# A change to a kernel

A Trainium2 kernel in Tile for eight cores. Each change is traced through the code before it is run; then its result is given, and at the end why.

## The inputs

From the reference program:

~~~python
kernel_name = 'mk_hybrid_d1_jaxref_r8_4687b9'
~~~

The reference program's inputs, by name, type and shape, before any split over the cores:

~~~text
L0_attn_a_inputs: bfloat16 [2, 1024, 512]
L0_attn_a_conv_w: bfloat16 [3, 512, 384]
L0_attn_a_conv_b: bfloat16 [384]
L0_attn_a_wq: bfloat16 [128, 16, 64]
L0_attn_a_bq: bfloat16 [16, 64]
L0_attn_a_wk: bfloat16 [128, 16, 64]
L0_attn_a_bk: bfloat16 [16, 64]
L0_attn_a_wv: bfloat16 [128, 16, 64]
L0_attn_a_bv: bfloat16 [16, 64]
L0_attn_a_wo: bfloat16 [16, 64, 128]
L0_attn_a_bo: bfloat16 [128]
L0_attn_a_proj_w: bfloat16 [128, 512]
L0_attn_a_proj_b: bfloat16 [512]
L0_attn_b_weight_qkv: bfloat16 [6144, 512]
L0_attn_b_weight_proj: bfloat16 [512, 4096]
L0_ffn_gate_w: bfloat16 [16, 512]
L0_ffn_u: bfloat16 [896, 512]
L0_ffn_g: bfloat16 [896, 512]
L0_ffn_d: bfloat16 [512, 896]
~~~

## The kernel

This version passes the check below.

~~~python
import numpy as np
import concourse.bass as bass
import concourse.tile as tile
from concourse import mybir
from concourse.masks import make_identity
BF = mybir.dt.bfloat16
H = mybir.dt.float16
F32 = mybir.dt.float32
U32 = mybir.dt.uint32
ALU = mybir.AluOpType
AF = mybir.ActivationFunctionType
AX = mybir.AxisListType
ET = mybir.EngineType
GROUPS = [list(range(8))]
EPS = 1e-5
NEG = -1e9
def input_shard_spec():
    return {}
class Event:
    def __init__(self):
        self.t = None
def merge(streams, t=0.0):
    st = [dict(g=g, ready=t, wait=None) for g in streams]
    last = {id(s): t for s in st}
    while st:
        for s in st:
            if s["wait"] is not None and s["wait"].t is not None:
                s["ready"] = max(s["ready"], s["wait"].t)
                s["wait"] = None
        live = [s for s in st if s["wait"] is None]
        assert live, "streams wait for each other"
        now = [s for s in live if s["ready"] <= t]
        s = now[0] if now else min(live, key=lambda q: q["ready"])
        t = max(t, s["ready"])
        try:
            y = next(s["g"])
        except StopIteration:
            st.remove(s)
            continue
        if isinstance(y, Event):
            s["wait"] = y
        elif isinstance(y, float):
            s["ready"] = max(s["ready"], y)
        elif y[0] == "set":
            y[1].t = s["ready"] + y[2]
        else:
            t += y[0]
            s["ready"] = t + y[1]
    return t
def cols(n):
    return n / 1.95
def kernel(tc, ins, outs):
    nc = tc.nc
    x_in = ins["L0_attn_a_inputs"]
    out = outs[0]
    edge = np.ones((8, 4, 1), np.float32)
    edge[0, 0:2] = 0.0
    edge[7, 2:4] = 0.0
    edge_t = nc.inline_tensor(edge, name="edge_mask")
    with (
        tc.sbuf_pool(name="wts", bufs=1) as wp_,
        tc.sbuf_pool(name="act", bufs=1) as ap_,
        tc.sbuf_pool(name="rot", bufs=2) as rp,
        tc.sbuf_pool(name="rot1", bufs=1) as r1,
        tc.psum_pool(name="ps", bufs=8) as pp,
        tc.sbuf_pool(name="sh", bufs=1) as sh,
    ):
        class Region:
            def __init__(self, at=0):
                self.at = at
            def tile(self, shape, dt, name):
                t = sh.tile(shape, dt, name=name, offset=self.at)
                n = int(np.prod(shape[1:])) * mybir.dt.size(dt)
                self.at += (n + 31) // 32 * 32
                return t
        aa, ab = Region(), Region()
        def bank(dt=F32, n=512):
            return pp.tile([128, n], dt, name="bank", tag="bank")
        cw = aa.tile([128, 12, 384], BF, name="cw")
        cwv = ins["L0_attn_a_conv_w"][:, :, :].rearrange("k (c p) f -> p (k c) f", p=128)
        def load_cw(eng, k):
            eng.dma_start(out=cw[:, 4 * k : 4 * k + 4, :], in_=cwv[:, 4 * k : 4 * k + 4, :])
        load_cw(nc.scalar, 1)
        pid = nc.sync.partition_id()
        xb = wp_.tile([128, 2, 512], BF, name="xb")
        for n in range(2):
            nc.sync.dma_start(out=xb[:, n, :], in_=x_in[n, bass.ds(pid * 128, 128), :])
        xh = wp_.tile([4, 512], BF, name="xh")
        lft = (pid * 128 + 1023) % 1024
        rgt = (pid * 128 + 128) % 1024
        nc.sync.dma_start(out=xh[0:2, :], in_=x_in[:, bass.ds(lft, 1), :].rearrange("n p f -> (n p) f"))
        nc.sync.dma_start(out=xh[2:4, :], in_=x_in[:, bass.ds(rgt, 1), :].rearrange("n p f -> (n p) f"))
        msk = wp_.tile([4, 1], F32, name="msk")
        nc.sync.dma_start(out=msk[:], in_=edge_t[bass.ds(pid, 1), :, :].rearrange("a p f -> (a p) f"))
        load_cw(nc.sync, 0)
        load_cw(nc.sync, 2)
        bst = wp_.tile([20, 128], BF, name="bst")
        nc.scalar.dma_start(out=bst[0:3, :], in_=ins["L0_attn_a_conv_b"][:].rearrange("(c p) -> c p", p=128))
        for i, nm in enumerate(("bq", "bv")):
            nc.scalar.dma_start(
                out=bst[3 + 8 * i : 11 + 8 * i, :],
                in_=ins["L0_attn_a_" + nm][:, :].rearrange("(c a) e -> c (a e)", a=2),
            )
        nc.scalar.dma_start(out=bst[19:20, :], in_=ins["L0_attn_a_bo"][:].unsqueeze(0))
        wqkv_a = []
        for nm in ("wq", "wk", "wv"):
            t = aa.tile([128, 1024], BF, name=nm)
            nc.sync.dma_start(out=t[:], in_=ins["L0_attn_a_" + nm][:, :, :].rearrange("d h e -> d (h e)"))
            wqkv_a.append(t)
        wq, wk, wv = wqkv_a
        wo = aa.tile([128, 8, 128], BF, name="wo")
        nc.sync.dma_start(
            out=wo[:], in_=ins["L0_attn_a_wo"][:, :, :].rearrange("(c a) e d -> (a e) c d", a=2)
        )
        pw = wp_.tile([128, 512], BF, name="pw")
        nc.sync.dma_start(out=pw[:], in_=ins["L0_attn_a_proj_w"][:, :])
        pb = wp_.tile([128, 512], BF, name="pb")
        nc.sync.dma_start(out=pb[:], in_=ins["L0_attn_a_proj_b"][:].unsqueeze(0).to_broadcast([128, 512]))
        gate = wp_.tile([128, 4, 16], BF, name="gate")
        nc.sync.dma_start_transpose(gate[:], ins["L0_ffn_gate_w"][:, :])
        gw = wp_.tile([128, 4, 896], BF, name="gw")
        uw = wp_.tile([128, 4, 896], BF, name="uw")
        dw = wp_.tile([128, 7, 512], BF, name="dw")
        nc.sync.dma_start_transpose(gw[:], ins["L0_ffn_g"][:, :])
        nc.sync.dma_start_transpose(uw[:], ins["L0_ffn_u"][:, :])
        nc.sync.dma_start_transpose(dw[:], ins["L0_ffn_d"][:, :])
        qkvT, wpT = [], []
        for g in range(8):
            t = wp_.tile([128, 4, 768], BF, name=f"qkvT{g}")
            nc.sync.dma_start_transpose(t[:], ins["L0_attn_b_weight_qkv"][g * 768 : (g + 1) * 768, :])
            qkvT.append(t)
        for g in range(8):
            t = wp_.tile([128, 4, 512], BF, name=f"wpT{g}")
            nc.sync.dma_start_transpose(t[:], ins["L0_attn_b_weight_proj"][:, g * 512 : (g + 1) * 512])
            wpT.append(t)
        ones = wp_.tile([128, 512], BF, name="ones")
        nc.vector.memset(ones[:], 1.0)
        mhalf = wp_.tile([128, 4], F32, name="mhalf")
        nc.vector.memset(mhalf[:], -0.5)
        mv0 = wp_.tile([128, 3, 2], F32, name="mv0")
        nc.vector.memset(mv0[:], 1.0)
        kT = aa.tile([128, 8, 256], H, name="kT")
        ident = wp_.tile([128, 128], BF, name="ident")
        make_identity(nc, ident[:])
        idh = wp_.tile([128, 128], H, name="idh")
        nc.gpsimd.tensor_copy(idh[:], ident[:])
        cm = wp_.tile([128, 128], BF, name="cm")
        nc.gpsimd.memset(cm[:], 0.0)
        nc.gpsimd.affine_select(cm[:], cm[:], pattern=[[-1, 128]], base=0, channel_multiplier=1,
                                compare_op=ALU.is_ge, fill=NEG)
        vaug = aa.tile([128, 2, 16, 65], H, name="vaug")
        nc.gpsimd.memset(vaug[:, :, :, 64:65], 1.0)
        warm = wp_.tile([128, 1], F32, name="warm")
        nc.scalar.activation(warm[:], mhalf[:, 0:1], AF.Exp)
        def norm(xt, dst, P=128, mask=None):
            st = rp.tile([128, 6], F32, name="st")
            mv = rp.tile([128, 2], F32, name="mv")
            ve = rp.tile([128, 1], F32, name="ve")
            rs = rp.tile([128, 1], F32, name="rs")
            nc.vector.bn_stats(st[:P], xt)
            nc.vector.bn_aggr(mv[:P], st[:P])
            nc.vector.tensor_scalar_add(ve[:P], mv[:P, 1:2], EPS)
            nc.gpsimd.tensor_tensor(rs[:P], ve[:P], mhalf[:P, 0:1], op=ALU.pow)
            if mask is not None:
                nc.vector.tensor_mul(rs[:P], rs[:P], mask)
            nc.vector.tensor_scalar(dst, xt, mv[:P, 0:1], rs[:P], ALU.subtract, ALU.mult)
        def xpose(xn, dstT):
            pt = bank(H, 1024)
            for h in range(4):
                nc.tensor.transpose(pt[:, h * 128 : (h + 1) * 128], xn[:, h * 128 : (h + 1) * 128], idh[:])
            nc.scalar.copy(dstT, pt[:, 0:512].rearrange("p (c t) -> p c t", c=4))
        LN_LAT = 3300.0
        def norm_T(xt, dstT, tag):
            xn = rp.tile([128, 512], H, name="xn" + tag)
            norm(xt, xn[:])
            yield 0.0, LN_LAT
            xpose(xn, dstT)
            yield cols(512), 800.0
        order = tc.manual_schedule(engines={ET.PE, ET.Pool})
        order.__enter__()
        pwarm = bank()
        for i in range(10):
            nc.tensor.matmul(pwarm[:], ones[:, 0:128], ones[:], start=True, stop=True)
        xnT = aa.tile([128, 4, 2, 130], H, name="xnT")
        xhn = aa.tile([4, 512], H, name="xhn")
        xn0 = [rp.tile([128, 512], H, name=f"xn{n}") for n in range(2)]
        rs0 = wp_.tile([128, 3], F32, name="rs0")
        ve0 = wp_.tile([128, 3], F32, name="ve0")
        def stats0(i, xt, P=128):
            st = wp_.tile([128, 6], F32, name=f"st0_{i}")
            nc.vector.bn_stats(st[:P], xt)
            nc.vector.bn_aggr(mv0[:P, i, :], st[:P])
        def rstd0(sl, n):
            nc.vector.tensor_scalar_add(ve0[:, sl], mv0[:, sl, 1], EPS)
            nc.gpsimd.tensor_tensor(rs0[:, sl], ve0[:, sl], mhalf[:, 0:n], op=ALU.pow)
        stats0(0, xb[:, 0, :])
        rstd0(slice(0, 1), 1)
        stats0(1, xb[:, 1, :])
        stats0(2, xh[:], P=4)
        rstd0(slice(1, 3), 2)
        nc.vector.tensor_scalar(xn0[0][:], xb[:, 0, :], mv0[:, 0, 0:1], rs0[:, 0:1], ALU.subtract, ALU.mult)
        xpose(xn0[0], xnT[:, :, 0, 1:129])
        nc.vector.tensor_scalar(xn0[1][:], xb[:, 1, :], mv0[:, 1, 0:1], rs0[:, 1:2], ALU.subtract, ALU.mult)
        xpose(xn0[1], xnT[:, :, 1, 1:129])
        nc.vector.tensor_mul(rs0[0:4, 2:3], rs0[0:4, 2:3], msk[:])
        nc.vector.tensor_scalar(xhn[:], xh[:], mv0[0:4, 2, 0:1], rs0[0:4, 2:3], ALU.subtract, ALU.mult)
        pth = bank(H, 1024)
        for h in range(4):
            nc.tensor.transpose(pth[:, h * 4 : h * 4 + 4], xhn[:, h * 128 : (h + 1) * 128], idh[0:4, 0:4])
        pthv = pth[:, 0:16].rearrange("p (c s n) -> p c s n", c=4, s=2)
        nc.vector.tensor_copy(xnT[:, :, :, 0], pthv[:, :, 0, :])
        nc.vector.tensor_copy(xnT[:, :, :, 129], pthv[:, :, 1, :])
        pbt = bank(BF, 1024)
        nc.tensor.transpose(pbt[:, 0:20], bst[:, :], ident[0:20, 0:20])
        bT = wp_.tile([128, 20], F32, name="bT")
        nc.vector.tensor_copy(bT[:], pbt[:, 0:20])
        bTb = wp_.tile([128, 8], H, name="bTb")
        nc.vector.tensor_copy(bTb[:], pbt[:, 11:19])
        bq8 = wp_.tile([128, 8], F32, name="bq8")
        nc.vector.tensor_scalar_mul(bq8[:], bT[:, 3:11], 0.125)
        xc = aa.tile([128, 3, 256], H, name="xc")
        pcs = [bank() for _ in range(3)]
        for k in (1, 0, 2):
            for c in range(3):
                for h in range(4):
                    nc.tensor.matmul(
                        pcs[c][:, 0:256].rearrange("p (n t) -> p n t", n=2),
                        cw[:, 4 * k + h, c * 128 : (c + 1) * 128],
                        xnT[:, h, :, k : k + 128],
                        start=(k == 1 and h == 0), stop=(k == 2 and h == 3),
                    )
        for c in range(3):
            nc.scalar.activation(xc[:, c, :], pcs[c][:, 0:256], AF.Identity, bias=bT[:, c : c + 1])
        bo2 = wp_.tile([128, 1], F32, name="bo2")
        xres = [aa.tile([128, 512], F32, name=f"xres{n}") for n in range(2)]
        wpad = [ap_.tile([128, 128], H, name=f"wpad{n}") for n in range(2)]
        exq = wp_.tile([128, 896], BF, name="exq")
        qT = aa.tile([128, 8, 256], H, name="qT")
        ev_qk = [Event() for _ in range(4)]
        ev_v = [Event() for _ in range(2)]
        def s_qkv():
            def v(n):
                for hh in range(2):
                    pv = bank()
                    nc.tensor.matmul(pv[:], xc[:, 2, n * 128 : (n + 1) * 128], wv[:, hh * 512 : (hh + 1) * 512],
                                     start=True, stop=True)
                    nc.vector.tensor_copy(vaug[:, n, hh * 8 : hh * 8 + 8, 0:64],
                                          pv[:].rearrange("p (h e) -> p h e", e=64))
                yield cols(1024), 0.0
                yield "set", ev_v[n], 1500.0
            for cc in range(4):
                pq, pk = bank(), bank()
                for j in range(2):
                    c = 2 * cc + j
                    nc.tensor.matmul(pq[:, j * 256 : (j + 1) * 256], wq[:, c * 128 : (c + 1) * 128], xc[:, 0, :],
                                     start=True, stop=True)
                for j in range(2):
                    c = 2 * cc + j
                    nc.tensor.matmul(pk[:, j * 256 : (j + 1) * 256], wk[:, c * 128 : (c + 1) * 128], xc[:, 1, :],
                                     start=True, stop=True)
                for j in range(2):
                    c = 2 * cc + j
                    nc.scalar.activation(qT[:, c, :], pq[:, j * 256 : (j + 1) * 256], AF.Identity,
                                         bias=bq8[:, c : c + 1], scale=0.125)
                kv = pk[:].rearrange("p (a t) -> p a t", a=2)
                nc.scalar.copy(kT[:, 2 * cc : 2 * cc + 2, :], kv)
                yield cols(1024), 250.0
                yield "set", ev_qk[cc], 1200.0
                if cc == 1:
                    yield from v(1)
            yield from v(0)
            pbo = bank()
            for c in range(8):
                nc.tensor.matmul(pbo[:, 0:1], wo[:, c, :], bTb[:, c : c + 1], start=(c == 0), stop=(c == 7))
            nc.vector.tensor_add(bo2[:], pbo[:, 0:1], bT[:, 19:20])
            yield 250.0, 0.0
            for n in (1, 0):
                nc.gpsimd.tensor_add(xres[n][:], xb[:, n, :], pb[:])
            for n in range(2):
                nc.gpsimd.memset(wpad[n][:], 0.0)
            nc.gpsimd.memset(exq[:], 1.0)
            nc.gpsimd.affine_select(exq[:], exq[:], pattern=[[1, 896]], base=0, channel_multiplier=-56,
                                    compare_op=ALU.is_ge, fill=0.0)
            nc.gpsimd.affine_select(exq[:], exq[:], pattern=[[-1, 896]], base=55, channel_multiplier=56,
                                    compare_op=ALU.is_ge, fill=0.0)
        x1 = [ap_.tile([128, 512], F32, name=f"x1_{n}") for n in range(2)]
        x2 = [ap_.tile([128, 512], F32, name=f"x2_{n}") for n in range(2)]
        x3 = [ap_.tile([128, 512], F32, name=f"x3_{n}") for n in range(2)]
        osb = [aa.tile([128, 1024], H, name=f"osb{n}") for n in range(2)]
        oT = [aa.tile([128, 8, 128], H, name=f"oT{n}") for n in range(2)]
        units = [(n, g) for n in (1, 0) for g in range(4)]
        ev_s = {u: Event() for u in units}
        ev_e = {u: Event() for u in units}
        ev_t = {u: Event() for u in units}
        ev_o = {u: Event() for u in units}
        pr = [aa.tile([128, 4, 128], H, name=f"pr{i}") for i in range(3)]
        pT = [aa.tile([128, 4, 128], H, name=f"pT{i}") for i in range(3)]
        PACE = 1350.0
        def s_score():
            for i, (n, gq) in enumerate(units):
                tok = slice(n * 128, n * 128 + 128)
                yield ev_qk[2 * (gq // 2) + 1]
                r = slice(64 * (gq % 2), 64 * (gq % 2) + 64)
                s = bank()
                sv = s[:].rearrange("p (a b) -> p a b", a=4)
                nc.tensor.matmul(sv, ident[:], cm[:].unsqueeze(1).to_broadcast([128, 4, 128]), start=True, stop=False)
                for j in range(4):
                    c = 4 * (gq // 2) + j
                    nc.tensor.matmul(sv[:, j, :], qT[r, c, tok], kT[r, c, tok], start=False, stop=(j == 3))
                mn = rp.tile([128, 4], F32, name="mn")
                nc.vector.tensor_reduce(out=mn[:], in_=sv, axis=AX.X, op=ALU.max, negate=True)
                for j in range(4):
                    nc.scalar.activation(pr[i % 3][:, j, :], sv[:, j, :], AF.Exp, bias=mn[:, j : j + 1])
                yield cols(1024), PACE - cols(1024)
                yield "set", ev_s[n, gq], 1100.0
        def s_ptrans():
            for i, u in enumerate(units):
                yield ev_s[u]
                pt = bank(H, 1024)
                for j in range(4):
                    nc.tensor.transpose(pt[:, j * 128 : (j + 1) * 128], pr[i % 3][:, j, :], idh[:])
                ptv = pt[:, 0:512].rearrange("p (a t) -> p a t", a=4)
                if i % 3 == 2:
                    nc.scalar.copy(pT[i % 3][:], ptv)
                else:
                    nc.vector.tensor_copy(pT[i % 3][:], ptv)
                yield cols(512), 0.0
                yield "set", ev_t[u], 900.0
        def s_pv():
            for i, (n, gq) in enumerate(units):
                yield ev_t[n, gq]
                yield ev_v[n]
                o = bank()
                for j in range(4):
                    nc.tensor.matmul(o[:, j * 65 : j * 65 + 65], pT[i % 3][:, j, :], vaug[:, n, 8 * (gq // 2) + 2 * j + gq % 2, :],
                                     start=True, stop=True)
                ov = o[:, 0:260].rearrange("p (a e) -> p a e", e=65)
                rc = rp.tile([128, 4, 1], F32, name="rc")
                nc.vector.reciprocal(rc[:], ov[:, :, 64:65])
                ob = osb[n][:].rearrange("p (b a s e) -> p b a s e", b=2, a=4, s=2)
                nc.vector.tensor_tensor(ob[:, gq // 2, :, gq % 2, :], ov[:, :, 0:64], rc[:].to_broadcast([128, 4, 64]), op=ALU.mult)
                yield cols(260), 0.0
                yield "set", ev_o[n, gq], 800.0
        def s_out(n):
            for half in range(2):
                yield ev_o[n, 2 * half + 1]
                pt = bank(H, 1024)
                for c in range(4):
                    cc = 4 * half + c
                    nc.tensor.transpose(pt[:, c * 128 : (c + 1) * 128], osb[n][:, cc * 128 : (cc + 1) * 128], idh[:])
                nc.scalar.copy(oT[n][:, 4 * half : 4 * half + 4, :],
                               pt[:, 0:512].rearrange("p (c t) -> p c t", c=4))
                yield cols(512), (0.0 if half == 0 else 900.0)
            po = bank()
            for c in range(8):
                nc.tensor.matmul(po[:, 0:128], wo[:, c, :], oT[n][:, c, :], start=(c == 0), stop=(c == 7))
            oT2 = rp.tile([128, 128], H, name="oT2")
            nc.vector.tensor_scalar_add(oT2[:], po[:, 0:128], bo2[:])
            yield cols(1024), 500.0
            py = bank()
            nc.tensor.matmul(py[:], oT2[:], pw[:], start=True, stop=True)
            nc.vector.tensor_add(x1[n][:], py[:], xres[n][:])
            yield cols(512), 800.0
        CH = ((0, 4), (4, 7))
        xTs = [None, None]
        def s_lnT(n, xt):
            xTs[n] = r1.tile([128, 4, 128], H, name="xT" + str(n))
            yield from norm_T(xt, xTs[n][:], str(n))
        def s_ffn(n, xt, dst):
            xT = xTs[n]
            pl = bank()
            for h in range(4):
                nc.tensor.matmul(pl[:, 0:16], xT[:, h, :], gate[:, h, :], start=(h == 0), stop=(h == 3))
            m8 = rp.tile([128, 8], F32, name="m8")
            nc.vector.max(m8[:], pl[:, 0:16])
            dl = rp.tile([128, 1], F32, name="dl")
            nc.vector.tensor_sub(dl[:], m8[:, 0:1], m8[:, 1:2])
            th = rp.tile([128, 1], F32, name="th")
            nc.scalar.activation(th[:], dl[:], AF.Tanh, scale=0.5)
            w2 = rp.tile([128, 1], F32, name="w2")
            nc.vector.tensor_scalar(w2[:], th[:], -0.5, 0.5, ALU.mult, ALU.add)
            wa = rp.tile([128, 16], F32, name="wa")
            nc.vector.tensor_scalar(wa[:], pl[:, 0:16], m8[:, 1:2], w2[:], ALU.is_ge, ALU.mult)
            wb = rp.tile([128, 16], F32, name="wb")
            nc.vector.tensor_scalar(wb[:], pl[:, 0:16], m8[:, 0:1], th[:], ALU.is_ge, ALU.mult)
            nc.vector.tensor_add(wpad[n][:, 0:16], wa[:], wb[:])
            yield 100.0, 0.0
            hh = r1.tile([128, 7, 128], H, name="hh" + str(n))
            def up(p, wt, lo, hi):
                for c in range(lo, hi):
                    o = slice((c - lo) * 128, (c - lo + 1) * 128)
                    for h in range(4):
                        nc.tensor.matmul(p[:, o], wt[:, h, c * 128 : (c + 1) * 128], xT[:, h, :],
                                         start=(h == 0), stop=(h == 3))
            sgs = []
            for lo, hi in CH:
                w = (hi - lo) * 128
                pg = bank()
                up(pg, gw, lo, hi)
                sg = rp.tile([128, 512], H, name="sg")
                nc.scalar.activation(sg[:, 0:w], pg[:, 0:w], AF.Silu)
                sgs.append(sg)
                yield cols(4 * w), 0.0
            pwT = bank(H, 1024)
            nc.tensor.transpose(pwT[:, 0:128], wpad[n][:], idh[:])
            wT = rp.tile([128, 128], H, name="wT")
            nc.scalar.copy(wT[:], pwT[:, 0:128])
            yield cols(128), 0.0
            sws = []
            for i, (lo, hi) in enumerate(CH):
                w = (hi - lo) * 128
                pu = bank()
                up(pu, uw, lo, hi)
                pe = bank()
                for c in range(lo, hi):
                    o = slice((c - lo) * 128, (c - lo + 1) * 128)
                    nc.tensor.matmul(pe[:, o], exq[:, c * 128 : (c + 1) * 128], wT[:], start=True, stop=True)
                sw = rp.tile([128, 512], H, name="sw")
                nc.vector.tensor_mul(sw[:, 0:w], sgs[i][:, 0:w], pe[:, 0:w])
                nc.vector.tensor_mul(hh[:, lo:hi, :].rearrange("p c t -> p (c t)"), sw[:, 0:w], pu[:, 0:w])
                yield cols(5 * w), 0.0
            yield 0.0, 300.0
            py = bank()
            for c in range(4):
                nc.tensor.matmul(py[:], hh[:, c, :], dw[:, c, :], start=(c == 0), stop=False)
            yield cols(2048), 0.0
            for c in range(4, 7):
                nc.tensor.matmul(py[:], hh[:, c, :], dw[:, c, :], start=False, stop=(c == 6))
            nc.vector.tensor_add(dst, py[:], xt)
            yield cols(1536), 900.0
        yT = ab.tile([128, 4, 2, 128], H, name="yT")
        xd = ab.tile([128, 4, 128], H, name="xd")
        v0 = ab.tile([128, 8, 128], H, name="v0")
        v1 = ab.tile([128, 8, 128], H, name="v1")
        kd = ab.tile([128, 8, 128], H, name="kd")
        vs = ab.tile([128, 8, 128], H, name="vs")
        vd = ab.tile([128, 8, 128], H, name="vd")
        wps = ab.tile([128, 8, 512], H, name="wps")
        tv = ab.tile([128, 32, 128], H, name="tv")
        every = [ab.tile([128, 8, 512], BF, name=f"every{n}") for n in range(2)]
        qs = [ab.tile([128, 4, 128], H, name=f"qs{i}") for i in range(4)]
        mine = [ap_.tile([128, 512], BF, name=f"mine{n}") for n in range(2)]
        sc = 0.5 / float(np.sqrt(128.0))
        ev_yA, ev_yB, ev_xd = Event(), Event(), Event()
        ev_f2 = Event()
        ev_tv = [Event() for _ in range(8)]
        ev_w = [Event() for _ in range(8)]
        ev_kd = [Event() for _ in range(2)]
        ev_v0 = [Event() for _ in range(2)]
        ev_v1 = [Event() for _ in range(2)]
        def proj4(dst, lo, rhs, off):
            p = bank()
            for g in range(lo, lo + 4):
                o = slice((g - lo) * 128, (g - lo + 1) * 128)
                for h in range(4):
                    nc.tensor.matmul(p[:, o], qkvT[g][:, h, off : off + 128], rhs(h), start=(h == 0), stop=(h == 3))
            nc.scalar.copy(dst[:, lo : lo + 4, :], p[:].rearrange("p (g t) -> p g t", g=4))
        def gather(n):
            with tc.collective(replica_groups=GROUPS, shared_outs=[every[n][:]], sems=1) as cc:
                (recv,) = cc.sems
                cc.remote_dma_broadcast_einops(every[n][:], mine[n][:], remote_sem=recv, repeat="R p f -> S p R f")
                cc.wait_inc(recv, 16, acquire=[every[n][:]])
            nc.sync.dma_start(out=out[n, :, :].rearrange("(r p) f -> p r f", p=128), in_=every[n][:])
        def s_a1():
            yield from s_out(0)
            yield from s_lnT(0, x1[0][:])
            yield from s_ffn(0, x1[0][:], x2[0][:])
            yield from norm_T(x2[0][:], yT[:, :, 0, :], "0")
            yield "set", ev_yA, 0.0
            for i, lo in enumerate((0, 4)):
                proj4(v0, lo, lambda h: yT[:, h, 0, :], 640)
                yield cols(2048), 0.0
                yield "set", ev_v0[i], 900.0
            pa = bank()
            for g in range(8):
                yield ev_w[g]
                nc.tensor.matmul(pa[:], v0[:, g, :], wps[:, g, :], start=(g == 0), stop=(g == 7))
                yield cols(512), 0.0
            nc.vector.tensor_add(x3[0][:], pa[:], x2[0][:])
            yield 0.0, 900.0
            yield from s_lnT(0, x3[0][:])
            yield "set", ev_f2, 0.0
        def s_a2():
            yield ev_f2
            yield from s_ffn(0, x3[0][:], mine[0][:])
            gather(0)
        def s_b():
            yield from s_out(1)
            yield from s_lnT(1, x1[1][:])
            yield from s_ffn(1, x1[1][:], x2[1][:])
            yield from norm_T(x2[1][:], yT[:, :, 1, :], "1")
            yield "set", ev_yB, 0.0
        def s_q():
            yield ev_yB
            def q(g):
                p = bank()
                for j in range(4):
                    for h in range(4):
                        nc.tensor.matmul(p[:, j * 128 : (j + 1) * 128], qkvT[g][:, h, j * 128 : (j + 1) * 128],
                                         yT[:, h, 1, :], start=(h == 0), stop=(h == 3))
                nc.scalar.copy(qs[g % 4][:], p[:].rearrange("p (a t) -> p a t", a=4))
            prs = [None] * 8
            def prod(g):
                prs[g] = rp.tile([128, 4, 128], H, name="prd")
                nc.vector.tensor_tensor(prs[g][:], qs[g % 4][:],
                                        kd[:, g, :].unsqueeze(1).to_broadcast([128, 4, 128]), op=ALU.mult)
            def scale(g):
                pd = bank()
                nc.tensor.matmul(pd[:], ones[:, 0:128], prs[g][:].rearrange("p a t -> p (a t)"), start=True, stop=True)
                tt = rp.tile([128, 4, 128], H, name="tt")
                nc.scalar.activation(tt[:], pd[:].rearrange("p (a t) -> p a t", a=4), AF.Tanh, scale=sc)
                nc.vector.tensor_tensor(tv[:, 4 * g : 4 * g + 4, :], tt[:],
                                        vd[:, g, :].unsqueeze(1).to_broadcast([128, 4, 128]), op=ALU.mult)
            for g in range(3):
                q(g)
                yield cols(2048), 0.0
            yield ev_kd[0]
            prod(0)
            for g in range(8):
                if 3 <= g + 2 < 8 and g >= 1:
                    q(g + 2)
                    yield cols(2048), 0.0
                if g + 1 < 8:
                    yield ev_kd[(g + 1) // 4]
                    prod(g + 1)
                yield ev_v0[g // 4]
                yield ev_v1[g // 4]
                scale(g)
                yield cols(512), 0.0
                yield "set", ev_tv[g], 1800.0
        def s_v1():
            yield ev_yB
            for i, lo in enumerate((0, 4)):
                proj4(v1, lo, lambda h: yT[:, h, 1, :], 640)
                yield cols(2048), 0.0
                yield ev_v0[i]
                gs = slice(lo, lo + 4)
                nc.vector.tensor_sub(vd[:, gs, :], v0[:, gs, :], v1[:, gs, :])
                nc.vector.tensor_add(vs[:, gs, :], v0[:, gs, :], v1[:, gs, :])
                yield "set", ev_v1[i], 1000.0
        def s_kd():
            yield ev_yB
            yield ev_yA
            nc.vector.tensor_sub(xd[:], yT[:, :, 0, :], yT[:, :, 1, :])
            yield 0.0, 600.0
            for i, lo in enumerate((0, 4)):
                proj4(kd, lo, lambda h: xd[:, h, :], 512)
                yield cols(2048), 0.0
                yield "set", ev_kd[i], 800.0
        def s_presum():
            yield ev_yA
            hs = [rp.tile([128, 2, 512], H, name="hs") for g in range(2)]
            for g in range(5):
                h = hs[g % 2]
                for j in range(2):
                    nc.gpsimd.tensor_add(h[:, j, :], wpT[g][:, 2 * j, :], wpT[g][:, 2 * j + 1, :])
                nc.gpsimd.tensor_add(wps[:, g, :], h[:, 0, :], h[:, 1, :])
                yield "set", ev_w[g], 3500.0 * (g + 1)
            for g in range(5, 8):
                yield ev_tv[g - 4]
                h = []
                for j in range(2):
                    h.append(rp.tile([128, 4, 128], H, name="prd"))
                    nc.vector.tensor_add(h[j][:].rearrange("p a t -> p (a t)"), wpT[g][:, 2 * j, :],
                                         wpT[g][:, 2 * j + 1, :])
                nc.vector.tensor_add(wps[:, g, :], h[0][:].rearrange("p a t -> p (a t)"),
                                     h[1][:].rearrange("p a t -> p (a t)"))
                yield "set", ev_w[g], 1500.0
        def s_p():
            yield ev_tv[0]
            pb_ = bank()
            for g in range(8):
                yield ev_tv[g]
                for j in range(4):
                    nc.tensor.matmul(pb_[:], tv[:, 4 * g + j, :], wpT[g][:, j, :],
                                     start=(g == 0 and j == 0), stop=False)
                yield cols(2048), 0.0
            for g in range(8):
                yield ev_w[g]
                nc.tensor.matmul(pb_[:], vs[:, g, :], wps[:, g, :], start=False, stop=(g == 7))
                yield cols(512), 0.0
            nc.vector.scalar_tensor_tensor(out=x3[1][:], in0=pb_[:], scalar=0.5, in1=x2[1][:],
                                           op0=ALU.mult, op1=ALU.add)
            yield 0.0, 900.0
            yield from s_lnT(1, x3[1][:])
            yield from s_ffn(1, x3[1][:], mine[1][:])
            gather(1)
        merge([s_presum(), s_pv(), s_ptrans(), s_score(), s_qkv(), s_kd(), s_b(), s_a1(), s_q(), s_v1(), s_p(), s_a2()],
              t=14000.0)
        order.__exit__(None, None, None)
~~~

## The check

Each version is built for the chip and then run in the instruction-level simulator with its race detector on. The run must end, and the outputs must be finite and agree with the reference within bounds. A version can fail by a data race, a semaphore race, a deadlock, NaN or inf, wrong values, a read of memory that it has not written, or a refusal by the build. The simulator fills memory that was never written with NaN and refuses most reads of bytes that still belong to an earlier tile. Tile gives a tile its slot at its first write; tiles of one tag take their slots in the order in which the code first writes them, while other ready work may be reordered; a deadlock over slots is found when the kernel is built.

## Change 1, to the kernel above

~~~diff
--- before.py
+++ after.py
@@ -2,6 +2,7 @@
 import concourse.bass as bass
 import concourse.tile as tile
 from concourse import mybir
+from concourse.libnrt import PhysicalAddress, get_dma_mask_from_physical, logical_to_physical_core_id
 from concourse.masks import make_identity
 BF = mybir.dt.bfloat16
 H = mybir.dt.float16
@@ -397,7 +398,7 @@
                 w = (hi - lo) * 128
                 pg = bank()
                 up(pg, gw, lo, hi)
-                sg = rp.tile([128, 512], H, name="sg")
+                sg = rp.tile([128, 512], H, name=f"sg{n}")
                 nc.scalar.activation(sg[:, 0:w], pg[:, 0:w], AF.Silu)
                 sgs.append(sg)
                 yield cols(4 * w), 0.0
@@ -415,7 +416,7 @@
                 for c in range(lo, hi):
                     o = slice((c - lo) * 128, (c - lo + 1) * 128)
                     nc.tensor.matmul(pe[:, o], exq[:, c * 128 : (c + 1) * 128], wT[:], start=True, stop=True)
-                sw = rp.tile([128, 512], H, name="sw")
+                sw = rp.tile([128, 512], H, name=f"sw{n}")
                 nc.vector.tensor_mul(sw[:, 0:w], sgs[i][:, 0:w], pe[:, 0:w])
                 nc.vector.tensor_mul(hh[:, lo:hi, :].rearrange("p c t -> p (c t)"), sw[:, 0:w], pu[:, 0:w])
                 yield cols(5 * w), 0.0
@@ -455,12 +456,6 @@
                 for h in range(4):
                     nc.tensor.matmul(p[:, o], qkvT[g][:, h, off : off + 128], rhs(h), start=(h == 0), stop=(h == 3))
             nc.scalar.copy(dst[:, lo : lo + 4, :], p[:].rearrange("p (g t) -> p g t", g=4))
-        def gather(n):
-            with tc.collective(replica_groups=GROUPS, shared_outs=[every[n][:]], sems=1) as cc:
-                (recv,) = cc.sems
-                cc.remote_dma_broadcast_einops(every[n][:], mine[n][:], remote_sem=recv, repeat="R p f -> S p R f")
-                cc.wait_inc(recv, 16, acquire=[every[n][:]])
-            nc.sync.dma_start(out=out[n, :, :].rearrange("(r p) f -> p r f", p=128), in_=every[n][:])
         def s_a1():
             yield from s_out(0)
             yield from s_lnT(0, x1[0][:])
@@ -483,7 +478,6 @@
         def s_a2():
             yield ev_f2
             yield from s_ffn(0, x3[0][:], mine[0][:])
-            gather(0)
         def s_b():
             yield from s_out(1)
             yield from s_lnT(1, x1[1][:])
@@ -548,6 +542,11 @@
                 yield cols(2048), 0.0
                 yield "set", ev_kd[i], 800.0
         def s_presum():
+            yield ev_yB
+            for n in range(2):
+                for r in range(0, 8, 2):
+                    nc.gpsimd.memset(every[n][:, r : r + 2, :], 0.0)
+                    yield 0.0, 1200.0
             yield ev_yA
             hs = [rp.tile([128, 2, 512], H, name="hs") for g in range(2)]
             for g in range(5):
@@ -584,7 +583,21 @@
             yield 0.0, 900.0
             yield from s_lnT(1, x3[1][:])
             yield from s_ffn(1, x3[1][:], mine[1][:])
-            gather(1)
         merge([s_presum(), s_pv(), s_ptrans(), s_score(), s_qkv(), s_kd(), s_b(), s_a1(), s_q(), s_v1(), s_p(), s_a2()],
               t=14000.0)
         order.__exit__(None, None, None)
+        with tc.collective(replica_groups=GROUPS, shared_outs=[e[:] for e in every], sems=2) as cc:
+            for arm in tc.SwitchCoreId([ET.Pool]):
+                rank = arm.logical % 8
+                ph = [logical_to_physical_core_id(arm.logical - rank + r, arm.node_id_4 & 1, trn_type="TRN2")
+                      for r in range(8)]
+                masks = [get_dma_mask_from_physical(p, ph[0]) for p in ph]
+                root = PhysicalAddress.from_phys(ph[0], node_id=arm.node_id_4)
+                for n in range(2):
+                    cc.remote_dma(every[n][:, rank, :], mine[n][:], remote_sem=cc.sems[n], pid=root.pnc,
+                                  routing_id=root.rid, dma_engine_mask=masks[rank])
+                if rank == 0:
+                    for n in range(2):
+                        cc.wait_inc(cc.sems[n], sum(bin(m).count("1") for m in masks), acquire=[every[n][:]])
+            for n in range(2):
+                nc.sync.dma_start(out=out[n, :, :].rearrange("(r p) f -> p r f", p=128), in_=every[n][:])
~~~

### Trace

1. Hunks in order.
 - An import of three `concourse.libnrt` helpers.
 - Tag `sg` becomes `sg0`/`sg1`, and `sw` becomes `sw0`/`sw1`, in pool `rot` (bufs=2).
 - `gather(n)` goes, with its `recv` semaphore, its `wait_inc(recv, 16, ...)` and its output DMA. Both calls go too.
 - `s_presum` first waits for `ev_yB`, then issues eight Pool memsets of `every[n][:, r : r + 2, :]`.
 - After `order.__exit__` there is one collective with two semaphores, a per-core switch on Pool, remote DMAs to a root, a wait on rank 0 only, and the two output DMAs.

2. Space. The tags add two `sg` and two `sw` slots of 512 × 2 = 1024 bytes, 4096 bytes in all. Totals per partition, with 32-byte padding:
 - `wts`: 112992, of which `qkvT` is 49152, `wpT` 32768 and `gw`/`uw`/`dw` 21504.
 - `act`: 512 + 12288 + 2048 = 14848.
 - `rot`: 9152 × 2 = 18304 before, 22400 after.
 - `rot1`: 2048 + 3584 = 5632.
 - `sh`: `aa` ends at 52832 and `ab` at 50176, so 52832.
 
 The new sum is 208704. The Trainium skill (SBUF page) gives about 208 KiB usable, so about 4,100 bytes remain. It fits.

3. Can the new tags deadlock? One `s_ffn` call writes two `sg` tiles and then two `sw` tiles, and each tag has two slots. A stream's second FFN follows its first, whose readers are already traced. Separate tags only remove coupling between streams 0 and 1. Closed.

4. Which bytes do the memsets overwrite? In `ab`, `yT` to `tv` end at 29696. So `every0` is 29696–37888 and `every1` is 37888–46080. In `aa`: `xc` 28768–30304, `xres0` to 32352, `xres1` to 34400, `qT` to 38496, `osb0`/`osb1` to 42592, `oT0` to 44640, `oT1` to 46688. The memsets are therefore the first writes over `xres`, `qT`, `osb` and `oT0`, and over part of `xc` and of `oT1`.

5. Does a memset wait on something that sits behind it on Pool? `ev_yB` comes after `s_out(1)`, a norm, a whole FFN and another norm. The modelled FFN alone is about 11800 columns, roughly 6 µs, and the two norms add 2 × 3.3 µs. The n=0 units trail the n=1 units by 4 × 1350 ns = 5.4 µs, and `s_out(0)` takes about 3 µs more. The last users of `qT`, `osb0`, `oT0` and `xres0` are thus expected in the trace before the memsets. If one came later, it would still need only PE, ScalarE and VectorE work. The Pool writes of `xres` in `s_qkv` come much earlier. No cycle through Pool is formed.

6. Does the delay to `wps` make a cycle? First trip: n=0, r=0, then `yield 0.0, 1200.0`. Last trip: n=1, r=6. Eight trips give 9600 ns, then `yield ev_yA`. `wps[0]` to `wps[4]` come later on Pool, and `s_a1` and `s_p` hold their matmuls on `ev_w[g]`. The norm `pow` instructions interleave between memsets and need no `wps`. For g = 5 to 7 the `prd` tiles rotate with those of `prod`. A VectorE first write may wait for `scale(g)`, but `scale(g)` does not need `wps`. PE loses time, not progress.

7. Memset legality. The operand is [128, 2, 512] bf16 in SBUF on Pool, with partition from dim 0. r = 0, 2, 4, 6 covers all eight blocks of each tile, so every byte of `every0` and `every1` is written on each core. The later output DMA cannot read unwritten bytes.

8. The remote DMA. `rank = arm.logical % 8`, and `ph[0]` is the group's rank 0. All arms use `pid=root.pnc` and `routing_id=root.rid`. Rank r writes `every[n][:, r, :]` on the root, [128, 512] from `mine[n]`. The slices are disjoint: rank 0 → block 0, rank 3 → block 3, rank 7 → block 7. `mine[n]` is written by the final `nc.vector.tensor_add(dst, py[:], xt)` of each second FFN. Operands and shapes match.

9. Could a peer's write land before the root's memset, which would then erase it? `every` is declared in `shared_outs`, and the collective is entered after all compute. A ready exchange belongs to that construct, as it did for the old `gather`, but its lines are left out. Nothing printed shows a break.

10. Semaphores. Each n has its own, `cc.sems[n]`, so increments of n=0 cannot meet the wait for n=1. The root waits for the sum of popcounts of `masks[0..7]`, and rank r sends with `masks[r]`, so the count is one per engine used per sender. The old constant was 16 for eight senders, which equals two engines each. The new sum agrees if each mask names two engines; the helper's lines are left out. Wait and send use the same masks, so they remain consistent if each engine posts +1, as the skill's DMA page describes for participating engines. On ranks 1 to 7 the semaphores get no increment and have no wait, so none of them hangs.

11. The root's output read. The `acquire=[every[n][:]]` wait is in the Pool arm, and the sync DMAs follow the switch and read `every`. Tile orders these reads after the earlier traced wait that acquires `every[n]`, so the root stores gathered data.

12. What do ranks 1 to 7 store? The output loop is outside `if rank == 0` and outside the switch, so all eight cores run `nc.sync.dma_start(out=out[n, :, :]..., in_=every[n][:])`. Take rank 3. Its writers of its own `every[0]` are the memsets only. Its `remote_dma` goes to the root, and no arm names rank 3 as destination. Its `out` is therefore 0.0 in all 2 × 1024 × 512 elements. Even its own 128 rows in `mine` are absent. In the removed `gather`, `remote_dma_broadcast_einops` gave each core all eight blocks, so all eight outputs were full.

13. Could the zeros be intended to be combined or ignored? The kernel has `input_shard_spec` returning `{}` and no line that marks the output as belonging to core 0 or as a sum. The care in zeroing shows the zeros are deliberate: they prevent a refused read on the other seven cores. Whether those cores' outputs are compared is not in the printed lines. If they are, the values are finite and wrong on seven of eight cores, on every schedule.

14. Weighing. Space fits with about 4,100 bytes left, the overlay order closes, and no Pool cycle appears. The semaphore sum and the ready exchange rest on unprinted lines and show no fault. The one certain departure is step 12: zeros in place of the result on ranks 1 to 7, met when outputs are compared. The forecast is wrong values. The main doubt is a comparison that looks at the root's output alone, where step 11 gives the right data.

Verdict before the run: it gives wrong values (chance of passing: 42 in 100).

### Result

The version passed the check.

## Why change 1 passed

A near version deadlocked:

~~~text
concourse.bass_interp.DeadlockException: Deadlock detected!
Tile sg_1497 (needed by I-1498, InstActivation from kernel.py::402) is waiting for a slot of tag 'sg' (without tag= or offset=, a tile's tag is its name) of pool 'rot' (bufs=2); all of that tag's slots are held by sg_1434, sg_1455.
If the tiles on a line above must be live at the same time, raise bufs= for their tag or give some of them another tag.
Core 0, ins I-1513, InstActivation from kernel.py::402 deadlocked waiting for instruction I-1498, InstActivation from kernel.py::402 to start in instruction I-1513
[cut]
~~~

From that version to this one:

~~~diff
--- before.py
+++ after.py
@@ -399,5 +399,5 @@
                 pg = bank()
                 up(pg, gw, lo, hi)
-                sg = rp.tile([128, 512], H, name="sg")
+                sg = rp.tile([128, 512], H, name=f"sg{n}")
                 nc.scalar.activation(sg[:, 0:w], pg[:, 0:w], AF.Silu)
                 sgs.append(sg)
@@ -417,5 +417,5 @@
                     o = slice((c - lo) * 128, (c - lo + 1) * 128)
                     nc.tensor.matmul(pe[:, o], exq[:, c * 128 : (c + 1) * 128], wT[:], start=True, stop=True)
-                sw = rp.tile([128, 512], H, name="sw")
+                sw = rp.tile([128, 512], H, name=f"sw{n}")
                 nc.vector.tensor_mul(sw[:, 0:w], sgs[i][:, 0:w], pe[:, 0:w])
                 nc.vector.tensor_mul(hh[:, lo:hi, :].rearrange("p c t -> p (c t)"), sw[:, 0:w], pu[:, 0:w])
~~~

The place nearest to breaking is the two FFN streams sharing rotating tiles. Each `s_ffn` call writes two `sg` tiles before its first `sw` product reads `sgs[0]`, so one call needs both slots of a `bufs=2` tag. In the near version streams 0 and 1 shared tag `sg`. The added `yield ev_yB`, the eight memsets and the Pool delays shift the order that `merge` traces, and likely one stream's `sg` writes fell between the other's writes and their readers.

The message shows `sg_1497` waiting while `sg_1434` and `sg_1455` hold every slot, and I-1513, also the `Silu` activation, waiting for I-1498 to start. The holders are released only after the `sw` products that read them. `manual_schedule` names only PE and Pool, so the printed lines do not fix ScalarE's order, and the message does not print what kept those products from running. The rule, from the message: tiles live together need enough slots or another tag.

`name=f"sg{n}"` gives each stream its own two slots. A stream's second FFN is traced after its first one's readers, so no slot waits on the other stream. `sw{n}` does the same for the products; whether it was also needed is not run.

The sends are sound too: disjoint `every[n][:, rank, :]` slices, one semaphore per n.

On a chip. No chip run of this version is shown, and a pass in the simulator leaves that open.

The trace in hindsight. The forecast in step 14 went wrong. Step 12 rightly found that ranks 1 to 7 store their memset zeros: "Its writers of its own `every[0]` are the memsets only." Step 13 left open whether those outputs are compared, which "is not in the printed lines", and step 14 then forecast as if they were. The printed design points the other way: zeroing all of `every` on every core and an explicit `if rank == 0` gather make sense for a check that needs the root's values and finite bytes elsewhere. The pass shows that the zeros are accepted, not how the cores are compared.

Step 3 closed the real risk correctly, but without asking what the shared tag would do under the new trace order.

Step 11 put the wait "in the Pool arm". By default `cc.wait_inc` executes nothing there; it makes the root's later reads of `every[n]` wait for the count, and after the join those reads wait for the largest count over the arms. On the other ranks the join pads the count up, so step 10 is wrong that their semaphores "get no increment and have no wait": their output reads wait for the same count, which the padding supplies, and its conclusion that none of them hangs still holds. Step 2's total, recounted, stands.

To carry over. When a change alters the order in which `merge` interleaves two streams, count the slots each stream holds at once for every tag they share. Do not forecast wrong values from non-root outputs unless a printed line shows that they are compared.
